# Layer-1 edge gates on the windowed path: dot products moved from VectorE to TensorE, with a lookahead pipeline over PE, ACT and DVE

A Trainium2 kernel in raw Bass, reviewed for correctness before it was run.

## The reference

~~~python
import numpy as np
import jax
import jax.numpy as jnp
def _softmax(x, axis=-1):
    return jax.nn.softmax(x, axis=axis)
def _gelu(x):
    return jax.nn.gelu(x, approximate=True)
def _silu(x):
    return jax.nn.silu(x)
def _sigmoid(x):
    return jax.nn.sigmoid(x)
def _layernorm(x, axis=-1, eps=1e-05):
    m = jnp.mean(x, axis=axis, keepdims=True)
    v = jnp.var(x, axis=axis, keepdims=True)
    return (x - m) / jnp.sqrt(v + eps)
def _scatter_add(tgt, idx, src, axis=0):
    return tgt.at[idx].add(src)
def _segment_sum(src, seg, n):
    return jax.ops.segment_sum(src, seg, n)
kernel_name = 'mk_gnn_preln_d2_gnn_r8_9b3e1d'
def setup_inputs(seed: int=0):
    np.random.seed(seed)
    _w = jnp.asarray
    def _rec_inputs():
        import jax
        import jax.numpy as jnp
        _gk = jax.random.key(seed)
        x = -0.0005121 + 1.001 * jax.random.normal(jax.random.fold_in(_gk, 1), (6250, 64), jnp.float32)
        _s = jax.random.randint(jax.random.fold_in(_gk, 2), (100000,), 0, 6250, jnp.int32)
        _d = jax.random.randint(jax.random.fold_in(_gk, 3), (100000,), 0, 6250, jnp.int32)
        _loop = jnp.arange(6250, dtype=jnp.int32)
        src = jnp.concatenate([_s, _d, _loop])
        dst = jnp.concatenate([_d, _s, _loop])
        _o = jnp.argsort(dst, stable=True)
        src = src[_o]
        dst = dst[_o]
        edge_attr_64 = -2.25437e-05 + 0.999858 * jax.random.normal(jax.random.fold_in(_gk, 12), (206250, 64), jnp.float32)
        edge_weight = jax.random.uniform(jax.random.fold_in(_gk, 14), (206250,), jnp.float32, 0.0, 0.999998)
        node_vec = jax.random.uniform(jax.random.fold_in(_gk, 15), (6250,), jnp.float32, 0.0, 0.999957)
        node_vec1 = jax.random.uniform(jax.random.fold_in(_gk, 16), (6250, 1), jnp.float32, 0.0, 0.999993)
        node_vec1_n2 = jax.random.uniform(jax.random.fold_in(_gk, 17), (6250, 1), jnp.float32, 0.0, 0.999993)
        return (x, src, dst, edge_attr_64, edge_weight, node_vec, node_vec1, node_vec1_n2)
    x, src, dst, edge_attr_64, edge_weight, node_vec, node_vec1, node_vec1_n2 = _rec_inputs()
    def _L0_gnn_setup():
        import jax, jax.numpy as jnp
        import numpy as np
        N_NODES = 6250
        N_EDGES = 50000
        D_IN = 64
        D_OUT = 64
        G_HID = 128
        F_HID = 64
        HEADS = 4
        NEG_SLOPE = 0.2
        def _lrelu(v):
            return jnp.where(v >= 0, v, NEG_SLOPE * v)
        key = jax.random.key(seed)
        ks = jax.random.split(key, 8)
        x = jax.random.normal(ks[0], (N_NODES, D_IN), dtype=jnp.float32)
        edge_index = jax.random.randint(ks[1], (2, N_EDGES), 0, N_NODES, dtype=jnp.int64)
        pos = jax.random.uniform(ks[2], (N_NODES,), dtype=jnp.float32)
        s = 0.05
        gate_w1 = jax.random.normal(ks[3], (HEADS, F_HID, 2 * D_IN), dtype=jnp.float32) * s
        gate_w2 = jax.random.normal(ks[4], (HEADS, 1, F_HID), dtype=jnp.float32) * s
        msg_w1 = jax.random.normal(ks[5], (HEADS, G_HID, 2 * D_IN), dtype=jnp.float32) * s
        msg_w2 = jax.random.normal(ks[6], (HEADS, D_OUT, G_HID), dtype=jnp.float32) * s
        return {'x': x, 'edge_index': edge_index, 'pos': pos, 'gate_w1': gate_w1, 'gate_w2': gate_w2, 'msg_w1': msg_w1, 'msg_w2': msg_w2}
    _L0_gnn_all = _L0_gnn_setup()
    _L0_gnn_in = {k: v for k, v in _L0_gnn_all.items() if k in ('gate_w1', 'gate_w2', 'msg_w1', 'msg_w2')}
    del _L0_gnn_all
    def _L1_gnn_setup():
        import jax, jax.numpy as jnp
        import numpy as np
        N_SRC = 12500
        N_DST = 12500
        E = 125000
        D = 64
        key = jax.random.key(seed)
        ks = jax.random.split(key, 10)
        return {'weight': jax.random.normal(ks[0], (N_SRC, D), jnp.float32) * 0.02, 'review_feat': jax.random.normal(ks[1], (E, D), jnp.float32), 'attn': jax.random.uniform(ks[2], (E,), jnp.float32), 'cj': jax.random.uniform(ks[3], (N_SRC, 1), jnp.float32), 'ci': jax.random.uniform(ks[4], (N_DST, 1), jnp.float32), 'prob_w': jax.random.normal(ks[5], (1, D), jnp.float32) * 0.1, 'review_score_w': jax.random.normal(ks[6], (1, D), jnp.float32) * 0.1, 'review_w': jax.random.normal(ks[7], (D, D), jnp.float32) * 0.1, 'src_idx': jax.random.randint(ks[8], (E,), 0, N_SRC, jnp.int32), 'dst_idx': jax.random.randint(ks[9], (E,), 0, N_DST, jnp.int32)}
    _L1_gnn_all = _L1_gnn_setup()
    _L1_gnn_in = {k: v for k, v in _L1_gnn_all.items() if k in ('prob_w', 'review_score_w', 'review_w')}
    del _L1_gnn_all
    return {'x': x, 'src': src, 'dst': dst, 'edge_attr_64': edge_attr_64, 'edge_weight': edge_weight, 'node_vec': node_vec, 'node_vec1': node_vec1, 'node_vec1_n2': node_vec1_n2, 'L0_gnn_gate_w1': _L0_gnn_in['gate_w1'], 'L0_gnn_gate_w2': _L0_gnn_in['gate_w2'], 'L0_gnn_msg_w1': _L0_gnn_in['msg_w1'], 'L0_gnn_msg_w2': _L0_gnn_in['msg_w2'], 'L1_gnn_prob_w': _L1_gnn_in['prob_w'], 'L1_gnn_review_score_w': _L1_gnn_in['review_score_w'], 'L1_gnn_review_w': _L1_gnn_in['review_w']}
def reference(x, src, dst, edge_attr_64, edge_weight, node_vec, node_vec1, node_vec1_n2, L0_gnn_gate_w1, L0_gnn_gate_w2, L0_gnn_msg_w1, L0_gnn_msg_w2, L1_gnn_prob_w, L1_gnn_review_score_w, L1_gnn_review_w):
    import jax
    import jax.numpy as jnp
    def _L0_gnn_ref(x, edge_index, pos, gate_w1, gate_w2, msg_w1, msg_w2):
        import jax, jax.numpy as jnp
        import numpy as np
        N_NODES = 6250
        N_EDGES = 50000
        D_IN = 64
        D_OUT = 64
        G_HID = 128
        F_HID = 64
        HEADS = 4
        NEG_SLOPE = 0.2
        def _lrelu(v):
            return jnp.where(v >= 0, v, NEG_SLOPE * v)
        row, col = (edge_index[0], edge_index[1])
        e = jnp.concatenate([x[row], x[col]], axis=-1)
        g1 = _lrelu(jnp.einsum('ef,hgf->heg', e, gate_w1))
        alpha = _lrelu(jnp.einsum('heg,hog->heo', g1, gate_w2))
        w_edge = pos[col][None, :, None]
        a = w_edge * jnp.exp(alpha)
        seg = lambda t: jax.ops.segment_sum(t, row, num_segments=N_NODES)
        rowsum = jax.vmap(seg)(a)
        inv = 1.0 / rowsum + 1e-16
        alpha_n = a * inv[:, row]
        m1 = _lrelu(jnp.einsum('ef,hgf->heg', e, msg_w1))
        beta = _lrelu(jnp.einsum('heg,hog->heo', m1, msg_w2))
        out_h = jax.vmap(seg)(alpha_n * beta)
        return jnp.mean(out_h, axis=0)
    def _L1_gnn_ref(weight, review_feat, attn, cj, ci, prob_w, review_score_w, review_w, src_idx, dst_idx):
        import jax, jax.numpy as jnp
        import numpy as np
        N_SRC = 12500
        N_DST = 12500
        E = 125000
        D = 64
        pa = jax.nn.sigmoid(review_feat @ prob_w.T)
        ra = jax.nn.sigmoid(review_feat @ review_score_w.T)
        rf = review_feat @ review_w.T
        h_src = weight[src_idx]
        cj_e = cj[src_idx]
        a = attn[:, None]
        m = (h_src * pa + rf * (ra * a)) * cj_e
        h = jax.ops.segment_sum(m, dst_idx, num_segments=ci.shape[0])
        return h * ci
    edge_index = jnp.stack([src, dst])
    h = jnp.maximum(_layernorm(x, axis=-1), 0.0)
    x = x + _L0_gnn_ref(h, edge_index, node_vec, L0_gnn_gate_w1, L0_gnn_gate_w2, L0_gnn_msg_w1, L0_gnn_msg_w2)
    h = jnp.maximum(_layernorm(x, axis=-1), 0.0)
    x = x + _L1_gnn_ref(h, edge_attr_64, edge_weight, node_vec1, node_vec1_n2, L1_gnn_prob_w, L1_gnn_review_score_w, L1_gnn_review_w, src, dst)
    return x
_drawn_inputs = setup_inputs
def setup_inputs(seed=0):
    import zlib
    import numpy as np
    out = dict(_drawn_inputs(seed))
    spreads = {}
    factors = {}
    for name, (base, spread) in spreads.items():
        noise = np.random.default_rng([zlib.crc32(name.encode()), seed]).standard_normal(out[name].shape)
        drawn = base * np.exp(spread * noise) if base else spread * noise
        out[name] = jnp.asarray(drawn.astype(out[name].dtype))
    for name, factor in factors.items():
        out[name] = (out[name] * factor).astype(out[name].dtype)
    return out
~~~

## The kernel before

This version passed the check below.

Parts that the change does not touch are left out, as marked.

~~~python
import concourse.bass as bass
import numpy as np
from concourse import mybir
from contextlib import ExitStack
F32, F32R, I32 = mybir.dt.float32, mybir.dt.float32r, mybir.dt.int32
ALU = mybir.AluOpType
ACT = mybir.ActivationFunctionType
AX = mybir.AxisListType
P = 128
N = 6250
D = 64
E = 206250
H = 4
NT = -(-N // P)
NP = NT * P
ROWS = NP + P
T = 4
COPIES = 2
B = T * P
NB = 4 * -(-E // (4 * B))
WIN0 = 32
WIN = 128
EP = NB * B
W0 = H * D + H + 1
W1 = 2 * D
NK = 6
NL = 3
CH = 7
NCH = NT // CH
SLOPE = 0.2
EPS = 1e-5
ZW = ROWS * W0 // P // 5
HID = NK * P
WT = HID + 2
NQ = NB // 4
LIST = EP // P
RUN = 16 * P
RUN_BITS = 11
SORT_BITS = RUN_BITS + 7
FIELD = 13
FIELD_MASK = (1 << FIELD) - 1
KEY_ONE = 0x40000000
KEY_LAST = 512.0
assert P * RUN >= EP and RUN == 4 * B and NP <= 1 << FIELD
assert COPIES == 2 and NT % CH == 0 and NB >= 12 and ROWS * W0 % (P * 5) == 0
def gnn(nc, x, src, dst, src_rows, dst_rows, dst_all, edge_attr, edge_weight, node_vec, node_vec1, node_vec1_n2,
        w1, gate_w2, msg_w2, prob_w, score_w, review_w, out):
    ctx = ExitStack()
    with ctx:
        def sb(name, shape, dt=F32):
            return ctx.enter_context(nc.sbuf_tensor(name, shape, dt))
        def pb(name, shape):
            return ctx.enter_context(nc.psum_tensor(name, shape, F32))
        def sem(name):
            return ctx.enter_context(nc.semaphore(name))
        def dram(name, shape, dt=F32):
            return nc.dram_tensor(name, shape, dt, kind="Internal").ap()
# ... lines 58 to 135 left out
        terms_quad = [terms0[0][:, :, :], terms0[1][:, :, :],
                      parts_flat[0][:, 4 * WT + NT * D:4 * WT + NT * D + T * W0].rearrange("p (t w) -> p t w", w=W0),
                      parts_flat[1][:, ZW + NB * T:ZW + NB * T + T * W0].rearrange("p (t w) -> p t w", w=W0)]
        gates_T = parts_flat[1][:, ZW + NB * T + T * W0:ZW + NB * T + T * W0 + 2 * P]
        hot_quad = [equal[0][:, :, :].rearrange("p t e -> p (t e)")[:, m * T * WIN0:(m + 1) * T * WIN0]
                    .rearrange("p (t w) -> p t w", w=WIN0) for m in range(4)]
        summed0 = [src_offset[:, t * W0:(t + 1) * W0] for t in range(T)]
        quad_sum = key_rows[0][:, :, :].rearrange("p t e -> p (t e)").bitcast(F32)[:, 0:W0]
        feat = [ends_T[j][:, 0:T * D].rearrange("p (t d) -> p t d", d=D) for j in range(2)]
        attn = [sb(f"attn{j}", [P, T]) for j in range(2)]
        ends1 = [scaled[j][:, 0:T * (D + 1)].rearrange("p (t d) -> p t d", d=D + 1) for j in range(2)]
        products = hidden[4][:, :].rearrange("p (a t d) -> p a t d", a=2, d=D)
        dots = sb("dots", [P, 2, T])
        gates = sb("gates", [P, 2, T])
        feat_gate = sb("feat_gate", [P, T])
        terms1 = [hidden[j][:, :].rearrange("p (t w) -> p t w", w=W1) for j in range(2)]
        summed1 = [hidden[2 + j][:, :].rearrange("p (t w) -> p t w", w=W1) for j in range(2)]
        ends1_windows = ends1 + [ends[j][:, :, 0:D + 1] for j in range(2)]
        feat_windows = feat + [key_rows[j][:, 0:2, :].rearrange("p t e -> p (t e)").bitcast(F32)
                               .rearrange("p (t d) -> p t d", d=D) for j in range(2)]
        terms1_windows = [hidden[m][:, :].rearrange("p (t w) -> p t w", w=W1) for m in range(4)]
        attn_windows = attn + [sb(f"attn{j}", [P, T]) for j in range(2, 4)]
        src_windows = src_sb + gather_sb
        hot = equal
        window_sum = sb("window_sum", [WIN, W1])
        inverse = sb("inverse", [P, CH, H])
        empty = sb("empty", [P, CH])
        mean = beta_scaled[:, 0:CH * D].rearrange("p (t d) -> p t d", d=D)
        feat_T = beta[0:D, :, :, :].rearrange("p t h d -> p (t h d)")[:, 0:CH * P].rearrange("d (t p) -> d t p", p=P)
        ps_T = pb("ps_T", [P, B])
        ps_hidden = [pb(f"ps_hidden{j}", [P, B]) for j in range(NL)]
        ps_beta = [pb(f"ps_beta{j}", [P, B]) for j in range(2)]
        ps_alpha = pb("ps_alpha", [P, B])
        ps_sum = pb("ps_sum", [P, B])
        alpha_turned = ps_alpha[:, 2 * P:4 * P].rearrange("p (t c r) -> p t c r", c=2, r=WIN0)[:, :, :, 0:2]
        loaded = sem("loaded")
        made = sem("made")
        zeroed = sem("zeroed")
        zeroed1 = sem("zeroed1")
        zeros_set = sem("zeros_set")
        weights_set = sem("weights_set")
        step = sem("step")
        sqrt_in = sem("sqrt_in")
        sqrt_out = sem("sqrt_out")
        tables = sem("tables")
        tables_split = sem("tables_split")
        edge_in = [sem(f"edge_in{j}") for j in range(2)]
# ... lines 183 to 197 left out
        dup_step = sem("dup_step")
        earlier_ready = sem("earlier_ready")
        summed = sem("summed")
        summed_ready = sem("summed_ready")
        scattered = [sem(f"scattered{c}") for c in range(COPIES)]
        part_sum = sem("part_sum")
        part_in = [sem(f"part_in{j}") for j in range(2)]
        part_free = sem("part_free")
        edge_in1 = [sem(f"edge_in1_{j}") for j in range(2)]
        gathered1 = [sem(f"gathered1_{j}") for j in range(2)]
        dot_step = sem("dot_step")
        gates_ready = sem("gates_ready")
        terms1_step = sem("terms1_step")
        dup_step1 = sem("dup_step1")
        summed1_done = sem("summed1_done")
        summed1_ready = sem("summed1_ready")
        scattered1 = [sem(f"scattered1_{t}") for t in range(T)]
        part_in1 = [sem(f"part_in1_{j}") for j in range(2)]
        part_sum1 = sem("part_sum1")
        copies_added = sem("copies_added")
        mean_step = sem("mean_step")
        feat_T_done = sem("feat_T_done")
        feat_T_ready = sem("feat_T_ready")
        review_done = sem("review_done")
        chunk_out = sem("chunk_out")
# ... lines 223 to 289 left out
        def fours(eng, body):
            for m in range(4):
                body(m, 0, m)
            with eng.Fori(1, NB // 4 - 1) as i:
                for m in range(4):
                    body(4 * i + m, i, m)
            for m in range(4):
                body(NB - 4 + m, NB // 4 - 1, m)
        def early(b):
            return isinstance(b, int) and b < 2
        def first_four(b):
            return isinstance(b, int) and b < 4
        def is_last(b):
            return isinstance(b, int) and b == NB - 1
        def is_last_two(b):
            return isinstance(b, int) and b >= NB - 2
        def added(b):
            return 16 * (T // COPIES) * b
        def settle(eng):
            eng.sem_inc(settled, 1)
        def nodes(dram_ap):
            return dram_ap.rearrange("(p t) w -> p t w", p=P)
        def project_bank(t, k):
            return (ps_hidden if t % 2 == 0 else ps_beta)[k]
        def column_bank(t):
            return (ps_T, ps_alpha)[t % 2]
        LAYER0_STEPS = [0]
        LOADS = 15 + H
# ... lines 318 to 331 left out
        TURNS = turns()
# ... lines 333 to 339 left out
        def _(sp):
# ... lines 341 to 345 left out
            sp.dma_start(msg_w2_sb[:, :, :], msg_w2).then_inc(loaded, 16)
            sp.dma_start(dots_w[:, 0, :], prob_w.broadcast_to([P, D])).then_inc(loaded, 16)
            sp.dma_start(dots_w[:, 1, :], score_w.broadcast_to([P, D])).then_inc(loaded, 16)
            sp.dma_start(review_w_sb[:, :], review_w).then_inc(loaded, 16)
            sp.dma_start(w1_near[:, :], w1[0:D, :]).then_inc(loaded, 16)
            sp.dma_start(dst_all_sb, dst_all).then_inc(loaded, 16)
            for a in range(2):
                sp.dma_start(w1_far[a * D:(a + 1) * D, :], w1[D:P, :]).then_inc(loaded, 16)
            sp.dma_start(runs[1][:, 0:LIST].bitcast(I32),
                         dst.rearrange("b p t -> (b p t)").rearrange("(p f) -> p f", p=P)).then_inc(loaded, 16)
            sp.dma_start(runs[0][:, 0:LIST].bitcast(I32),
                         src.rearrange("b p t -> (b p t)").rearrange("(p f) -> p f", p=P)).then_inc(loaded, 16)
            sp.wait_ge(weights_set, 1)
            for h in range(H):
                sp.dma_start(gate_w2_sb[(h % 2) * D:(h % 2 + 1) * D, h // 2, h % 2:h % 2 + 1],
                             gate_w2[h]).then_inc(loaded, 16)
            def load0(b, half, j):
                if not (isinstance(b, int) and b < 2):
                    sp.wait_ge(dup_step, 4 * (b - 1))
                    settle(sp)
                    sp.wait_ge(gathered[j], 128 * half)
                    settle(sp)
                sp.dma_start(src_sb[j][:, :], src[bass.ds(b, 1)]).then_inc(edge_in[j], 16)
                sp.dma_start(dst_sb[j][:, :], dst[bass.ds(b, 1)]).then_inc(edge_in[j], 16)
                sp.dma_start(key_rows[j][:, :, :],
                             src_rows[bass.ds(b, 1)].broadcast_to([P, T, P])).then_inc(edge_in[j], 16)
            def load_index(b, m):
                sp.dma_start(src_windows[m][:, :], by_src_dst[:, bass.ds(b * T, T)]).then_inc(index_in[m], 16)
            def load0_windows(b, quad, m):
                j = m % 2
                if not early(b):
                    sp.wait_ge(hidden_done, NK * (b - 1))
                    settle(sp)
                first = sp.value_load(first_src[0:1, bass.ds(b, 1)], min_val=0, max_val=N)
# ... lines 380 to 438 left out
            def load1(b, half, j):
                if isinstance(b, int) and b < 2:
                    sp.wait_ge(dup_step, 4 * NB)
                    sp.wait_ge(gathered[j], 128 * (NB // 2))
                    sp.wait_ge(hidden_done, NK * NB)
                else:
                    sp.wait_ge(dup_step1, 4 * (b - 1))
                    settle(sp)
                    sp.wait_ge(gathered1[j], 64 * half)
                    settle(sp)
                    sp.wait_ge(terms1_step, 4 * (b - 1))
                    settle(sp)
                sp.dma_start(src_sb[j][:, :], src[bass.ds(b, 1)]).then_inc(edge_in1[j], 16)
# ... lines 452 to 456 left out
            def load1_windows(b, quad, m):
# ... lines 458 to 461 left out
                else:
                    sp.wait_ge(gathered1w[m], 64 * quad)
                    settle(sp)
                    sp.wait_ge(terms1_step, 4 * (b - 3))
                    settle(sp)
                sp.dma_start(src_windows[m][:, :], src[bass.ds(b, 1)]).then_inc(edge_in1w[m], 16)
                sp.dma_start(feat_windows[m][:, :, :], edge_attr[bass.ds(b, 1)]).then_inc(edge_in1w[m], 16)
                sp.dma_start(attn_windows[m][:, :], edge_weight[bass.ds(b, 1)]).then_inc(edge_in1w[m], 16)
            with sp.If(fit):
# ... lines 471 to 665 left out
        def _(act):
# ... lines 667 to 732 left out
            def copy_quad(quad):
                act.wait_ge(summed, quad + 1)
                wait(act, quad_added, 64 * quad)
                nc.scalar.activation(quad_sum[:, :], ps_sum[:, 0:W0], ACT.Copy).then_inc(quad_copied, 1)
            def copy_gates(b):
                act.wait_ge(gates_done, b + 1)
                wait(act, gates_turned, b)
                nc.scalar.activation(gates_T, ps_alpha[:, 0:2 * P], ACT.Copy).then_inc(gates_copied, 1)
            def scale_alpha(b):
                act.wait_ge(gates_turned, b + 1)
                wait(act, alpha_ready, b)
                nc.scalar.activation(alpha_scaled[:, :].rearrange("p (t c r) -> p t c r", c=2, r=2), alpha_turned, ACT.Copy,
                                     scale=SLOPE).then_inc(alpha_scaled_ready, 1)
            def exp_alpha(b):
                act.wait_ge(alpha_ready, b + 1)
                wait(act, weight_ready, b)
                nc.scalar.activation(alpha_exp[:, :, :].rearrange("p t h -> p (t h)"), alpha[:, :],
# ... lines 750 to 770 left out
            def copy_column(t):
                act.wait_ge(h_turned, t + 1)
                if t >= 2:
                    act.wait_ge(projected, 2 * (t - 1))
                nc.scalar.activation(h_T[t % 2][:, :], column_bank(t)[0:D, 0:P], ACT.Copy).then_inc(h_T_ready, 1)
            nc.scalar.activation(w1_high[:, :], w1_far[:, :], ACT.Copy).then_inc(w_high_ready, 1)
            copy_column(0)
            copy_column(1)
            for t in range(NT):
                j = t % 2
                for k, n in enumerate((B, HID - B)):
# ... lines 782 to 784 left out
                    nc.scalar.activation(table_row[j][:, 0, k * B:k * B + n], project_bank(t, k)[:, 0:n],
                                         ACT.Copy).then_inc(high_ready, 1)
                if t + 2 < NT:
                    copy_column(t + 2)
# ... lines 789 to 795 left out
            for n, (k, inward, of, _) in enumerate(TURNS[:-1]):
                for i in range(2):
                    act.wait_ge(sort_turned, 4 * n + i + 1)
                    if inward or k == SORT_BITS:
                        nc.scalar.activation(runs[1 - of][:, i * B:(i + 1) * B], turn_banks[i][:, :],
                                             ACT.Copy).then_inc(sort_moved, 1)
                    else:
                        nc.scalar.activation(runs[1 - of][:, i * B:(i + 1) * B], turn_banks[i][:, :],
                                             ACT.Copy, scale=signs[:, k - RUN_BITS:k - RUN_BITS + 1]).then_inc(sort_moved, 1)
            fit = fits(act)
            with act.If(fit):
# ... lines 807 to 826 left out
            def copy_sum1(b, j):
                act.wait_ge(summed1_done, b + 1)
                if not (isinstance(b, int) and b < 2):
                    for t in range(T):
                        act.wait_ge(scattered1[t], 16 * (b - 1))
                nc.scalar.activation(summed1[j][:, :, :].rearrange("p t w -> p (t w)"), ps_beta[j][:, :],
                                     ACT.Copy).then_inc(summed1_ready, 1)
            def edges1(b, half, j):
                act.wait_ge(dot_step, 4 * b + 4)
                wait(act, terms1_step, 4 * b)
                nc.scalar.activation(gates[:, :, :].rearrange("p a t -> p (a t)"),
                                     dots[:, :, :].rearrange("p a t -> p (a t)"), ACT.Sigmoid).then_inc(gates_ready, 1)
                if not (isinstance(b, int) and b == 0):
                    copy_sum1(b - 1, 1 - j)
            def edges1_windows(b, quad, m):
                act.wait_ge(dot_step, 4 * b + 4)
                wait(act, terms1_step, 4 * b)
                nc.scalar.activation(gates[:, :, :].rearrange("p a t -> p (a t)"),
                                     dots[:, :, :].rearrange("p a t -> p (a t)"), ACT.Sigmoid).then_inc(gates_ready, 1)
                if m == 0 and not first_four(b):
                    copy_window(quad - 1)
            def copy_window(quad):
                act.wait_ge(summed1_done, 4 * quad + 4)
                wait(act, window_added, 16 * quad)
                nc.scalar.activation(window_sum[:, :], ps_beta[0][0:WIN, 0:W1], ACT.Copy).then_inc(window_copied, 1)
            with act.If(fit):
                fours(act, edges1_windows)
                copy_window(NB // 4 - 1)
            with act.Else():
                blocks(act, edges1)
                copy_sum1(NB - 1, 1)
            for c in range(NCH):
                act.wait_ge(feat_T_done, c + 1)
                wait(act, review_done, c)
                nc.scalar.activation(feat_T[:, 0:4, :].rearrange("d t p -> d (t p)"), ps_hidden[0][0:D, :],
                                     ACT.Copy).then_inc(feat_T_ready, 1)
                nc.scalar.activation(feat_T[:, 4:CH, :].rearrange("d t p -> d (t p)"), ps_hidden[1][0:D, 0:(CH - 4) * P],
                                     ACT.Copy).then_inc(feat_T_ready, 1)
        @block.vector
        def _(dve):
            def link(ins):
                LAYER0_STEPS[0] += 1
                ins.then_inc(step, 1)
                dve.wait_ge(step, LAYER0_STEPS[0])
            nc.vector.memset(zeros, 0.0).then_inc(zeros_set, 1)
            nc.vector.memset(gate_w2_sb[:, :, :], 0.0).then_inc(weights_set, 1)
            for m in range(4):
                link(nc.vector.memset(terms_quad[m][:, :, W0 - 1:W0], 1.0))
            def norm(n):
                def wide(k):
                    return stat[:, k, :].unsqueeze(2).broadcast_to([P, NT, D])
                link(nc.vector.tensor_reduce(out=stat[:, 0, :], in_=x_sb[:, :, :], axis=AX.X, op=ALU.add))
                link(nc.vector.tensor_scalar(stat[:, 0, :], stat[:, 0, :], 1.0 / D, None, ALU.mult))
                link(nc.vector.tensor_tensor(centered[:, :, :], x_sb[:, :, :], wide(0), ALU.subtract))
                link(nc.vector.tensor_tensor(squares, centered[:, :, :], centered[:, :, :], ALU.mult))
                link(nc.vector.tensor_reduce(out=stat[:, 1, :], in_=squares, axis=AX.X, op=ALU.add))
                nc.vector.tensor_scalar(stat[:, 1, :], stat[:, 1, :], 1.0 / D, EPS, ALU.mult, ALU.add).then_inc(sqrt_in, 1)
                dve.wait_ge(sqrt_out, n)
                link(nc.vector.reciprocal(stat[:, 3, :], stat[:, 2, :]))
# ... lines 886 to 893 left out
            def find_targets(b, j, keys, here, before_equal, before_target):
# ... lines 895 to 899 left out
                nc.vector.tensor_tensor(earlier[:, :, :], equal[j][:, :, :].bitcast(F32),
                                        before[:, :].unsqueeze(1).broadcast_to([P, T, P]), ALU.mult).then_inc(here, 1)
                dve.wait_ge(here, 4 * b + 2)
                nc.vector.tensor_reduce(out=earlier_max[:, :], in_=earlier[:, :, :], axis=AX.X,
# ... lines 904 to 907 left out
            def turn_ends(b, j):
                dve.wait_ge(transposed, b + 1)
                wait(dve, hidden_done, NK * (b - 1))
                nc.vector.tensor_copy(ends_T[j][:, :], ps_T[:, :]).then_inc(ends_ready, 1)
            def rectify_chunk(b, k):
                dve.wait_ge(scaled_ready, NK * b + k + 1)
                if not (isinstance(b, int) and b == 0):
                    dve.wait_ge(second_done, NK * (b - 1) + k + 1)
                nc.vector.tensor_tensor(hidden[k][:, :], scaled[k % NL][:, :], ps_hidden[k % NL][:, :],
                                        ALU.max).then_inc(hidden_ready, 1)
            def rectify_beta(b, half):
                dve.wait_ge(beta_scaled_ready, 2 * b + half + 1)
# ... lines 920 to 923 left out
            def weigh_beta(b, j):
                dve.wait_ge(beta_ready, 2 * b + 2)
                dve.wait_ge(weight_ready, b + 1)
                nc.vector.tensor_tensor(
                    terms0[j][:, :, 0:H * D].rearrange("p t (h d) -> p t h d", h=H), beta[:, :, :, :],
                    terms0[j][:, :, H * D:H * D + H].unsqueeze(3).broadcast_to([P, T, H, D]),
                    ALU.mult).then_inc(terms_ready, 1)
            def targets0(b, j):
                def before_equal():
# ... lines 933 to 943 left out
            def edges0(b, half, j):
# ... lines 945 to 958 left out
                nc.vector.tensor_tensor(alpha[:, :], alpha_scaled[:, :], ps_alpha[:, 0:T * H],
                                        ALU.max).then_inc(alpha_ready, 1)
                targets0(b, j)
                rectify_chunk(b, 4)
# ... lines 963 to 965 left out
                nc.vector.tensor_tensor(terms0[j][:, :, H * D:H * D + H], alpha_exp[:, :, :],
                                        ends[j][:, :, 2 * D:2 * D + 1].broadcast_to([P, T, H]),
                                        ALU.mult).then_inc(weight_ready, 1)
                rectify_chunk(b, 5)
                if not is_last(b):
                    turn_ends(b + 1, 1 - j)
            def match_near(b, half, j):
                dve.wait_ge(window_in[j], 48 * (half + 1))
                wait(dve, hidden_done, NK * (b - 1))
                nc.vector.tensor_scalar(ends_hot[j][D:P, :], dst_rows_sb[j][D:P, :, :].rearrange("p t e -> p (t e)"),
                                        window[j][D:P, HID:HID + 1].bitcast(F32), None,
                                        ALU.is_equal).then_inc(hot_T_ready, 1)
            def rectify_chunk_windows(b, k):
                dve.wait_ge(scaled_ready, NK * b + k + 1)
                if not (isinstance(b, int) and b == 0):
                    if k < 2:
# ... lines 982 to 1151 left out
            dve.wait_ge(ends_step, 5)
            nc.vector.tensor_reduce(out=reach[:, 0:1], in_=reach[:, 1:7], axis=AX.X, op=ALU.max).then_inc(reach_ready, 1)
            def field_of(bank, shift):
                tiles = bank[:, :].bitcast(I32).rearrange("p (c q) -> p q c", q=P)[:, 0:NQ, :]
# ... lines 1156 to 1220 left out
            def edges1(b, half, j):
# ... lines 1222 to 1233 left out
                dve.wait_ge(edge_in1[j], 80 * (half + 1))
                wait(dve, dot_step, 4 * b)
                for a in range(2):
                    nc.vector.tensor_tensor(products[:, a, :, :], feat[j][:, :, :],
                                            dots_w[:, a, :].unsqueeze(1).broadcast_to([P, T, D]),
                                            ALU.mult).then_inc(dot_step, 1)
                wait(dve, gates_ready, b)
                for a in range(2):
                    dve.wait_ge(dot_step, 4 * b + 1 + a)
                    nc.vector.tensor_reduce(out=dots[:, a, :], in_=products[:, a, :, :], axis=AX.X,
                                            op=ALU.add).then_inc(dot_step, 1)
                find_targets(b, j, dst_sb, dup_step1, before_equal, before_target)
                dve.wait_ge(gates_ready, b + 1)
                nc.vector.tensor_tensor(feat_gate[:, :], gates[:, 1, :], attn[j][:, :], ALU.mult).then_inc(terms1_step, 1)
                dve.wait_ge(gathered1[j], 64 * (half + 1))
                if not (isinstance(b, int) and b < 2):
                    dve.wait_ge(summed1_done, b - 1)
                nc.vector.tensor_tensor(terms1[j][:, :, 0:D], ends1[j][:, :, 0:D],
                                        gates[:, 0, :].unsqueeze(2).broadcast_to([P, T, D]), ALU.mult).then_inc(terms1_step, 1)
                dve.wait_ge(terms1_step, 4 * b + 2)
                nc.vector.tensor_tensor(feat_gate[:, :].unsqueeze(2), feat_gate[:, :].unsqueeze(2),
                                        ends1[j][:, :, D:D + 1], ALU.mult).then_inc(terms1_step, 1)
                dve.wait_ge(terms1_step, 4 * b + 3)
                nc.vector.tensor_tensor(terms1[j][:, :, D:W1], feat[j][:, :, :],
                                        feat_gate[:, :].unsqueeze(2).broadcast_to([P, T, D]), ALU.mult).then_inc(terms1_step, 1)
            def edge_gates(b, quad, m):
                dve.wait_ge(edge_in1w[m], 48 * (quad + 1))
                wait(dve, dot_step, 4 * b)
                for a in range(2):
                    nc.vector.tensor_tensor(products[:, a, :, :], feat_windows[m][:, :, :],
                                            dots_w[:, a, :].unsqueeze(1).broadcast_to([P, T, D]),
                                            ALU.mult).then_inc(dot_step, 1)
                wait(dve, gates_ready, b)
                for a in range(2):
                    dve.wait_ge(dot_step, 4 * b + 1 + a)
                    nc.vector.tensor_reduce(out=dots[:, a, :], in_=products[:, a, :, :], axis=AX.X,
                                            op=ALU.add).then_inc(dot_step, 1)
            def edges1_windows(b, quad, m):
                edge_gates(b, quad, m)
                if not early(b):
                    dve.wait_ge(summed1_done, b - 1)
                nc.vector.tensor_tensor(hot[m % 2][:, :, :], columns[:, :].unsqueeze(1).broadcast_to([P, T, WIN]),
                                        offset[:, bass.ds(b * T, T)].unsqueeze(2).broadcast_to([P, T, WIN]),
                                        ALU.is_equal).then_inc(hot_ready, 1)
                dve.wait_ge(gates_ready, b + 1)
                nc.vector.tensor_tensor(feat_gate[:, :], gates[:, 1, :], attn_windows[m][:, :], ALU.mult).then_inc(terms1_step, 1)
                dve.wait_ge(gathered1w[m], 64 * (quad + 1))
                nc.vector.tensor_tensor(terms1_windows[m][:, :, 0:D], ends1_windows[m][:, :, 0:D],
                                        gates[:, 0, :].unsqueeze(2).broadcast_to([P, T, D]), ALU.mult).then_inc(terms1_step, 1)
                dve.wait_ge(terms1_step, 4 * b + 2)
                nc.vector.tensor_tensor(feat_gate[:, :].unsqueeze(2), feat_gate[:, :].unsqueeze(2),
                                        ends1_windows[m][:, :, D:D + 1], ALU.mult).then_inc(terms1_step, 1)
                dve.wait_ge(terms1_step, 4 * b + 3)
                nc.vector.tensor_tensor(terms1_windows[m][:, :, D:W1], feat_windows[m][:, :, :],
                                        feat_gate[:, :].unsqueeze(2).broadcast_to([P, T, D]), ALU.mult).then_inc(terms1_step, 1)
            with dve.If(fit):
                fours(dve, edges1_windows)
            with dve.Else():
                blocks(dve, edges1)
            def add_copies(c):
                q = parts[c % 2]
                dve.wait_ge(part_in1[c % 2], 64 * (c // 2 + 1))
                nc.vector.tensor_tensor(q[:, 0, :, 0:W1], q[:, 0, :, 0:W1], q[:, 1, :, 0:W1], ALU.add).then_inc(copies_added, 1)
                dve.wait_ge(part_sum1, c + 1)
                dve.wait_ge(copies_added, 2 * c + 1)
                nc.vector.tensor_tensor(q[:, 0, :, 0:W1], q[:, 0, :, 0:W1], q[:, 2, :, 0:W1], ALU.add).then_inc(copies_added, 1)
                dve.wait_ge(copies_added, 2 * c + 2)
            def finish_chunk(c, add):
                q = parts[c % 2]
                if add:
# ... lines 1304 to 1307 left out
                nc.vector.tensor_tensor(mean[:, :, :], q[:, 0, :, 0:D],
                                        ps_sum[:, 0:CH * D].rearrange("p (t d) -> p t d", t=CH), ALU.add).then_inc(mean_step, 1)
                dve.wait_ge(mean_step, c + 1)
                nc.vector.tensor_tensor(mean[:, :, :], mean[:, :, :],
                                        ci_sb[:, c * CH:(c + 1) * CH].unsqueeze(2).broadcast_to([P, CH, D]),
                                        ALU.mult).then_inc(part_free, 1)
                dve.wait_ge(part_free, NCH + c + 1)
                nc.vector.tensor_tensor(x_sb[:, c * CH:(c + 1) * CH, :], x_sb[:, c * CH:(c + 1) * CH, :],
                                        mean[:, :, :], ALU.add).then_inc(chunk_out, 1)
                dve.wait_ge(chunk_out, c + 1)
            with dve.If(fit):
# ... lines 1319 to 1324 left out
        def _(pe):
# ... lines 1326 to 1331 left out
            def first_product(b, k, j):
                if k == 0:
                    pe.wait_ge(ends_ready, b + 1)
                wait(pe, hidden_ready, NK * b + k + 1 - NL)
                nc.tensor.matmul(ps_hidden[k % NL][:, :], w1_sb[:, k * P:(k + 1) * P], ends_T[j][:, :],
                                 start=True, stop=True).then_inc(hidden_done, 1)
            def turn_far(b, quad, m):
                pe.wait_ge(gathered0[m], 64 * (quad + 1))
# ... lines 1340 to 1345 left out
            def first_product_windows(b, k, half, j):
                if k == 0:
                    pe.wait_ge(ends_hot_ready, b + 1)
                    pe.wait_ge(hot_T_ready, b + 1)
                    pe.wait_ge(window_in[j], 48 * (half + 1))
                wait(pe, hidden_ready, NK * b + k + 1 - NL)
                o = ps_hidden[k % NL][:, :]
                nc.tensor.matmul(o, w1_high[:, k * P:(k + 1) * P], ends_parts[j][:, :], start=True, stop=False)
                nc.tensor.matmul(o, window[j][:, k * P:(k + 1) * P], ends_hot[j][:, :],
                                 start=False, stop=True).then_inc(hidden_done, 1)
            def second_product(b, k):
                pe.wait_ge(hidden_ready, NK * b + k + 1)
                if k == 0:
                    wait(pe, alpha_ready, b)
                if k == 2:
                    wait(pe, beta_ready, 2 * b)
# ... lines 1362 to 1369 left out
            def sum_tile(b, t, j):
# ... lines 1371 to 1374 left out
                nc.tensor.matmul(ps_sum[:, 0:W0], equal[j][:, t, :].bitcast(F32), terms0[j][:, t, :],
                                 start=True, stop=True).then_inc(summed, 1)
            def gate_product(b):
                pe.wait_ge(hidden_ready, NK * b + 2)
                wait(pe, gates_copied, b)
                for f in range(2):
# ... lines 1381 to 1465 left out
            nc.tensor.matmul(ps_sum[:, 0:NB], ones[:, :], first_dst[:, :], start=True,
                             stop=True).then_inc(firsts_spread, 1)
            def turn_column(t):
                wait(pe, h_T_ready, t - 1)
                nc.tensor.transpose(column_bank(t)[0:D, 0:P], centered[:, t, :], ident[:, :]).then_inc(h_turned, 1)
            pe.wait_ge(step, STEPS_TABLE0 - 2)
            pe.wait_ge(w_low_ready, 2)
            for t in range(NT):
# ... lines 1474 to 1478 left out
                for k, n in enumerate((B, HID - B)):
                    wait(pe, low_ready, 2 * (t - 2) + k + 1)
                    nc.tensor.matmul(project_bank(t, k)[:, 0:n], h_T[t % 2][:, :], w1_near[:, k * B:k * B + n],
                                     start=True, stop=True).then_inc(projected, 1)
            def turn_run(of, steps):
                pe.wait_ge(sort_step, steps)
# ... lines 1485 to 1491 left out
            pe.wait_ge(spread_in, 5)
            nc.tensor.matmul(ps_sum[:, :], beta_scaled[:, 4 * P:5 * P], beta_scaled[:, 0:4 * P], start=True, stop=True).then_inc(quads_spread, 1)
            pe.wait_ge(reach_ready, 1)
            nc.tensor.transpose(ps_alpha[0:1, 0:P], reach[:, 0:1], ident[:, :]).then_inc(reach_turned, 1)
            fit = fits(pe)
            with pe.If(fit):
# ... lines 1498 to 1508 left out
                    sum_tile(NB - 1, t, 1)
            def edges1(b, half, j):
                pe.wait_ge(terms1_step, 4 * b + 4)
                pe.wait_ge(dup_step1, 4 * b + 1)
                if isinstance(b, int) and b < 2:
                    pe.wait_ge(beta_ready, 2 * NB)
                else:
                    pe.wait_ge(summed1_ready, b - 1)
                for t in range(T):
                    last = nc.tensor.matmul(ps_beta[j][:, t * W1:(t + 1) * W1], equal[j][:, t, :].bitcast(F32), terms1[j][:, t, :],
                                            start=True, stop=True)
                last.then_inc(summed1_done, 1)
            def edges1_windows(b, quad, m):
                pe.wait_ge(terms1_step, 4 * b + 4)
                pe.wait_ge(hot_ready, b + 1)
                if m == 0:
                    if first_four(b):
                        pe.wait_ge(beta_ready, 2 * NB)
                    else:
                        pe.wait_ge(window_copied, quad)
                for t in range(T):
                    last = nc.tensor.matmul(ps_beta[0][0:WIN, 0:W1], hot[m % 2][:, t, :].bitcast(F32), terms1_windows[m][:, t, :],
                                            start=(m == 0 and t == 0), stop=(m == 3 and t == T - 1))
                last.then_inc(summed1_done, 1)
            with pe.If(fit):
                fours(pe, edges1_windows)
            with pe.Else():
                blocks(pe, edges1)
            def project_sums(c, added):
                if added:
                    pe.wait_ge(copies_added, 2 * c + 2)
                else:
                    pe.wait_ge(part_in1[c % 2], 16 * (c // 2 + 1))
                wait(pe, feat_T_ready, 2 * c)
                for t in range(CH):
                    last = nc.tensor.transpose(ps_hidden[t // 4][0:D, (t % 4) * P:(t % 4 + 1) * P],
                                               parts[c % 2][:, 0, t, D:W1], ident[:, :])
                last.then_inc(feat_T_done, 1)
# ... lines 1547 to 1558 left out
NORM_STEPS = 8
STEPS_TABLE0 = 4 + NORM_STEPS + 2
STEPS_TABLE1 = STEPS_TABLE0 + 6 * NCH + NORM_STEPS + 2
def kernel(x, src, dst, edge_attr_64, edge_weight, node_vec, node_vec1, node_vec1_n2, L0_gnn_gate_w1,
# ... lines 1563 to 1588 left out
    args = [nc.dram_tensor(k, a.shape, mybir.dt.from_np(a.dtype), kind="ExternalInput").ap() for k, a in arrays.items()]
    out = nc.dram_tensor("out", (NP, D), F32, kind="ExternalOutput").ap()
# ... lines 1591 to 1594 left out
~~~

## The change

The two per-edge dot products of layer 1 (`prob_w` and `score_w`) leave VectorE, where they cost two wide multiplies and two reductions per block. TensorE now transposes the edge features two tiles at a time, ScalarE copies them to SBUF, and a small matmul against the block-diagonal `dots_pair` gives all the dots of a block. ScalarE applies the sigmoid straight from PSUM into a four-deep `gates_quad`. Transposes run two blocks ahead and dots one block ahead, so VectorE only builds the one-hot matrix and the terms.

~~~diff
--- before.py
+++ after.py
@@ -144,8 +144,11 @@
         feat = [ends_T[j][:, 0:T * D].rearrange("p (t d) -> p t d", d=D) for j in range(2)]
         attn = [sb(f"attn{j}", [P, T]) for j in range(2)]
         ends1 = [scaled[j][:, 0:T * (D + 1)].rearrange("p (t d) -> p t d", d=D + 1) for j in range(2)]
         products = hidden[4][:, :].rearrange("p (a t d) -> p a t d", a=2, d=D)
+        dots_pair = sb("dots_pair", [P, 2 * T])
+        turned_feat = [hidden[4 + j][:, 0:2 * P] for j in range(2)]
+        gates_quad = beta_scaled[:, 0:8 * T].rearrange("p (m t a) -> p m t a", t=T, a=2)
         dots = sb("dots", [P, 2, T])
         gates = sb("gates", [P, 2, T])
         feat_gate = sb("feat_gate", [P, T])
         terms1 = [hidden[j][:, :].rearrange("p (t w) -> p t w", w=W1) for j in range(2)]
@@ -166,8 +169,10 @@
         ps_hidden = [pb(f"ps_hidden{j}", [P, B]) for j in range(NL)]
         ps_beta = [pb(f"ps_beta{j}", [P, B]) for j in range(2)]
         ps_alpha = pb("ps_alpha", [P, B])
         ps_sum = pb("ps_sum", [P, B])
+        ps_feat = ps_hidden[0:2]
+        ps_dots = [ps_hidden[2], ps_alpha]
         alpha_turned = ps_alpha[:, 2 * P:4 * P].rearrange("p (t c r) -> p t c r", c=2, r=WIN0)[:, :, :, 0:2]
         loaded = sem("loaded")
         made = sem("made")
         zeroed = sem("zeroed")
@@ -206,8 +211,13 @@
         edge_in1 = [sem(f"edge_in1_{j}") for j in range(2)]
         gathered1 = [sem(f"gathered1_{j}") for j in range(2)]
         dot_step = sem("dot_step")
         gates_ready = sem("gates_ready")
+        pair_set = sem("pair_set")
+        pair_in = sem("pair_in")
+        feat_turned = sem("feat_turned")
+        feat_copied = sem("feat_copied")
+        dots_done = sem("dots_done")
         terms1_step = sem("terms1_step")
         dup_step1 = sem("dup_step1")
         summed1_done = sem("summed1_done")
         summed1_ready = sem("summed1_ready")
@@ -298,8 +308,10 @@
         def early(b):
             return isinstance(b, int) and b < 2
         def first_four(b):
             return isinstance(b, int) and b < 4
+        def is_after(b, n):
+            return isinstance(b, int) and b >= n
         def is_last(b):
             return isinstance(b, int) and b == NB - 1
         def is_last_two(b):
             return isinstance(b, int) and b >= NB - 2
@@ -358,8 +370,13 @@
             sp.wait_ge(weights_set, 1)
             for h in range(H):
                 sp.dma_start(gate_w2_sb[(h % 2) * D:(h % 2 + 1) * D, h // 2, h % 2:h % 2 + 1],
                              gate_w2[h]).then_inc(loaded, 16)
+            sp.wait_ge(pair_set, 1)
+            for t in range(2):
+                for a, w in enumerate((prob_w, score_w)):
+                    sp.dma_start(dots_pair[t * D:(t + 1) * D, 2 * t + a:2 * t + a + 1],
+                                 w.rearrange("o d -> d o")).then_inc(pair_in, 16)
             def load0(b, half, j):
                 if not (isinstance(b, int) and b < 2):
                     sp.wait_ge(dup_step, 4 * (b - 1))
                     settle(sp)
@@ -837,20 +854,34 @@
                 nc.scalar.activation(gates[:, :, :].rearrange("p a t -> p (a t)"),
                                      dots[:, :, :].rearrange("p a t -> p (a t)"), ACT.Sigmoid).then_inc(gates_ready, 1)
                 if not (isinstance(b, int) and b == 0):
                     copy_sum1(b - 1, 1 - j)
+            def copy_feat(b, m):
+                act.wait_ge(feat_turned, b + 1)
+                if not early(b):
+                    act.wait_ge(dots_done, b - 1)
+                nc.scalar.activation(turned_feat[m % 2], ps_feat[m % 2][:, 0:2 * P], ACT.Copy).then_inc(feat_copied, 1)
+            def squash_dots(b, m):
+                act.wait_ge(dots_done, b + 1)
+                if not first_four(b):
+                    act.wait_ge(terms1_step, 4 * (b - 3))
+                nc.scalar.activation(gates_quad[:, m, :, :].rearrange("p t a -> p (t a)"), ps_dots[m % 2][:, 0:2 * T],
+                                     ACT.Sigmoid).then_inc(gates_ready, 1)
             def edges1_windows(b, quad, m):
-                act.wait_ge(dot_step, 4 * b + 4)
-                wait(act, terms1_step, 4 * b)
-                nc.scalar.activation(gates[:, :, :].rearrange("p a t -> p (a t)"),
-                                     dots[:, :, :].rearrange("p a t -> p (a t)"), ACT.Sigmoid).then_inc(gates_ready, 1)
+                if not is_after(b, NB - 2):
+                    copy_feat(b + 2, m)
+                if not is_after(b, NB - 1):
+                    squash_dots(b + 1, (m + 1) % 4)
                 if m == 0 and not first_four(b):
                     copy_window(quad - 1)
             def copy_window(quad):
                 act.wait_ge(summed1_done, 4 * quad + 4)
                 wait(act, window_added, 16 * quad)
                 nc.scalar.activation(window_sum[:, :], ps_beta[0][0:WIN, 0:W1], ACT.Copy).then_inc(window_copied, 1)
             with act.If(fit):
+                copy_feat(0, 0)
+                copy_feat(1, 1)
+                squash_dots(0, 0)
                 fours(act, edges1_windows)
                 copy_window(NB // 4 - 1)
             with act.Else():
                 blocks(act, edges1)
@@ -869,8 +900,9 @@
                 ins.then_inc(step, 1)
                 dve.wait_ge(step, LAYER0_STEPS[0])
             nc.vector.memset(zeros, 0.0).then_inc(zeros_set, 1)
             nc.vector.memset(gate_w2_sb[:, :, :], 0.0).then_inc(weights_set, 1)
+            nc.vector.memset(dots_pair[:, :], 0.0).then_inc(pair_set, 1)
             for m in range(4):
                 link(nc.vector.memset(terms_quad[m][:, :, W0 - 1:W0], 1.0))
             def norm(n):
                 def wide(k):
@@ -1255,32 +1287,20 @@
                                         ends1[j][:, :, D:D + 1], ALU.mult).then_inc(terms1_step, 1)
                 dve.wait_ge(terms1_step, 4 * b + 3)
                 nc.vector.tensor_tensor(terms1[j][:, :, D:W1], feat[j][:, :, :],
                                         feat_gate[:, :].unsqueeze(2).broadcast_to([P, T, D]), ALU.mult).then_inc(terms1_step, 1)
-            def edge_gates(b, quad, m):
-                dve.wait_ge(edge_in1w[m], 48 * (quad + 1))
-                wait(dve, dot_step, 4 * b)
-                for a in range(2):
-                    nc.vector.tensor_tensor(products[:, a, :, :], feat_windows[m][:, :, :],
-                                            dots_w[:, a, :].unsqueeze(1).broadcast_to([P, T, D]),
-                                            ALU.mult).then_inc(dot_step, 1)
-                wait(dve, gates_ready, b)
-                for a in range(2):
-                    dve.wait_ge(dot_step, 4 * b + 1 + a)
-                    nc.vector.tensor_reduce(out=dots[:, a, :], in_=products[:, a, :, :], axis=AX.X,
-                                            op=ALU.add).then_inc(dot_step, 1)
             def edges1_windows(b, quad, m):
-                edge_gates(b, quad, m)
                 if not early(b):
                     dve.wait_ge(summed1_done, b - 1)
                 nc.vector.tensor_tensor(hot[m % 2][:, :, :], columns[:, :].unsqueeze(1).broadcast_to([P, T, WIN]),
                                         offset[:, bass.ds(b * T, T)].unsqueeze(2).broadcast_to([P, T, WIN]),
                                         ALU.is_equal).then_inc(hot_ready, 1)
                 dve.wait_ge(gates_ready, b + 1)
-                nc.vector.tensor_tensor(feat_gate[:, :], gates[:, 1, :], attn_windows[m][:, :], ALU.mult).then_inc(terms1_step, 1)
+                nc.vector.tensor_tensor(feat_gate[:, :], gates_quad[:, m, :, 1], attn_windows[m][:, :],
+                                        ALU.mult).then_inc(terms1_step, 1)
                 dve.wait_ge(gathered1w[m], 64 * (quad + 1))
                 nc.vector.tensor_tensor(terms1_windows[m][:, :, 0:D], ends1_windows[m][:, :, 0:D],
-                                        gates[:, 0, :].unsqueeze(2).broadcast_to([P, T, D]), ALU.mult).then_inc(terms1_step, 1)
+                                        gates_quad[:, m, :, 0:1].broadcast_to([P, T, D]), ALU.mult).then_inc(terms1_step, 1)
                 dve.wait_ge(terms1_step, 4 * b + 2)
                 nc.vector.tensor_tensor(feat_gate[:, :].unsqueeze(2), feat_gate[:, :].unsqueeze(2),
                                         ends1_windows[m][:, :, D:D + 1], ALU.mult).then_inc(terms1_step, 1)
                 dve.wait_ge(terms1_step, 4 * b + 3)
@@ -1517,9 +1537,29 @@
                 for t in range(T):
                     last = nc.tensor.matmul(ps_beta[j][:, t * W1:(t + 1) * W1], equal[j][:, t, :].bitcast(F32), terms1[j][:, t, :],
                                             start=True, stop=True)
                 last.then_inc(summed1_done, 1)
+            def turn_feat(b, quad, m):
+                pe.wait_ge(edge_in1w[m], 48 * (quad + 1))
+                if not early(b):
+                    pe.wait_ge(feat_copied, b - 1)
+                for g in range(2):
+                    last = nc.tensor.transpose(ps_feat[m % 2][:, g * P:(g + 1) * P],
+                                               feat_windows[m][:, 2 * g:2 * g + 2, :].rearrange("p t d -> p (t d)"), ident[:, :])
+                last.then_inc(feat_turned, 1)
+            def dot_product(b, m):
+                pe.wait_ge(feat_copied, b + 1)
+                if not early(b):
+                    pe.wait_ge(gates_ready, b - 1)
+                for g in range(2):
+                    last = nc.tensor.matmul(ps_dots[m % 2][:, 2 * T * g // 2:2 * T * (g + 1) // 2],
+                                            turned_feat[m % 2][:, g * P:(g + 1) * P], dots_pair[:, 0:T], start=True, stop=True)
+                last.then_inc(dots_done, 1)
             def edges1_windows(b, quad, m):
+                if not is_after(b, NB - 2):
+                    turn_feat(b + 2, quad + (m + 2) // 4, (m + 2) % 4)
+                if not is_after(b, NB - 1):
+                    dot_product(b + 1, (m + 1) % 4)
                 pe.wait_ge(terms1_step, 4 * b + 4)
                 pe.wait_ge(hot_ready, b + 1)
                 if m == 0:
                     if first_four(b):
@@ -1530,8 +1570,14 @@
                     last = nc.tensor.matmul(ps_beta[0][0:WIN, 0:W1], hot[m % 2][:, t, :].bitcast(F32), terms1_windows[m][:, t, :],
                                             start=(m == 0 and t == 0), stop=(m == 3 and t == T - 1))
                 last.then_inc(summed1_done, 1)
             with pe.If(fit):
+                pe.wait_ge(hidden_ready, NK * NB)
+                pe.wait_ge(alpha_ready, NB)
+                pe.wait_ge(pair_in, 64)
+                turn_feat(0, 0, 0)
+                turn_feat(1, 0, 1)
+                dot_product(0, 0)
                 fours(pe, edges1_windows)
             with pe.Else():
                 blocks(pe, edges1)
             def project_sums(c, added):
~~~

## The check

The check is the build for the chip, then a run in the instruction-level simulator with its race detector on. The run must end, and the outputs must be finite and agree with the reference within bounds. The ways it can end:

A. it passes
B. a data race: two accesses to the same memory (SBUF, PSUM or DRAM) that nothing orders, a PSUM bank conflict among them
C. a semaphore race: a wait that different increments can meet, or an increment or clear that is not ordered with a wait and can change what the wait sees
D. deadlock or hang: instructions wait on each other for ever, whether the build finds the cycle, the simulator stops, or the run times out
E. NaN or inf turns up in an output or on the way
F. wrong values: finite, but they differ from the reference by more than the check allows
G. a read of memory that was never written or still holds another tile's data, or an access out of bounds
H. the build refuses the kernel: no space, an operand or instruction that the hardware rules do not allow, or a check of the builder such as low-precision accumulation
I. the chip stops the program with an error

## The review, before the run

**Layout.** `dots_pair[t*D:(t+1)*D, 2*t+a]` makes columns 0..3 block diagonal. `dot_product` writes columns 4g..4g+3, so column 2·(2g+t)+a matches the `(t a)` view of `gates_quad`. Gate 0 still scales the source row and gate 1 the attention. `dots_pair` is zeroed (`pair_set`), loaded by four DMAs (4·16 = 64), and PE waits `pair_in, 64`. Both matmuls into a dot bank use `start=True` as single groups on disjoint columns, which keeps the data. This is safe.

**Trip counts.** NB = 404. `turn_feat` runs for 0, 1, then b+2 up to NB-1. `dot_product` and `squash_dots` run for 0, then b+1 up to NB-1. `copy_feat` matches `turn_feat`. The quad index `quad + (m+2)//4` is right at m = 2 and 3.

**PSUM.**
- `ps_feat[m%2]`: turn(b) waits `feat_copied, b-1`, so copy(b-2) is done.
- `ps_dots`: dot(b) waits `gates_ready, b-1`, so squash(b-2) is done.
- Entry from layer 0 is closed by `hidden_ready, NK*NB` and `alpha_ready, NB`.
- `project_sums` reuses `ps_hidden` after PE has waited `feat_copied` up to NB.

**SBUF across engines.**
- `turned_feat` (`hidden[4]`, `hidden[5]`): copy(b) waits `dots_done, b-1`. Layer 0's PE reads come earlier in PE order.
- `gates_quad[m]`: squash(b) waits `terms1_step, 4*(b-3)`, so block b-4 is finished.
- `gates_quad` shares `beta_scaled` with `mean`. ACT should reach it only after the second norm's square root, which follows layer 0's use of `mean`. That line is not shown, but DVE's `sqrt_out` wait requires it.
- `feat_windows`: SP reloads after `terms1_step, 4*(b-3)`. The chain gates_ready, dots_done, feat_copied, feat_turned puts PE's read before it.
- DVE lost its own `edge_in1w` wait, but the same chain covers `attn_windows`.

**Deadlock.** PE body b runs turn(b+2), dot(b+1), sum(b). ACT runs copy(b+2), squash(b+1), and `copy_window` at m = 0. At b = 4q, `copy_window(q-1)` needs sum(4q-1), which is already issued, and sum(4q) needs that copy. No cycle appears.

**Least trusted place: `feat_gate`.** It stays a single buffer.
- Step 4 of block b-1 reads it and raises `terms1_step` to 4b. Step 1 of block b overwrites it.
- Before the change, step 1 waited `gates_ready, b+1`, and ACT gave that only after `wait(act, terms1_step, 4 * b)`. The read was therefore known to be complete.
- `squash_dots(b)` now waits only for 4(b-3), twelve steps less.
- `summed1_done, b-1` proves only 4(b-1). DVE's last own wait, before step 4, is 4b-1. The removed `dot_step` waits no longer add a cross-engine trip.
- At b = 10, step 4 of block 9 raises the count to 40. Block 10's step 1 is sure of 39 from DVE's own wait and 36 from `summed1_done`; ACT's own `terms1_step` wait is for only 28. No semaphore shows that the read finished.

Only VectorE queue order separates the two accesses, with one `hot` instruction between. In a streaming pipeline the values would probably survive. A detector that takes order from semaphores would report a write against an unfinished read.

The surrounding code treats same-engine reuse as needing a wait. `dve.wait_ge(chunk_out, c + 1)` protects `mean` from the next chunk and has no visible read-after-write purpose. `wait(dve, dot_step, 4 * b)` did the same for `products`. The Trainium skill's VectorE page says the drain between instructions is not a data-visibility fence, but its measurements are of read-after-write. The doubt is whether the detector exempts write-after-read on one engine.

**Minor.** `dots_pair` adds 32 bytes per partition to a crowded SBUF. The `[64,1]` transposed loads are small but legal. fp32 transpose and dots are numerically harmless.

A 0.37, B 0.50, C 0.02, D 0.03, E 0.01, F 0.02, G 0.02, H 0.03, I 0.00

Forecast: B

## The result

The version failed with a data race.

~~~text
RaceCondition: Single-core race (core 0)
WRITE(feat_gate) without proper synchronization with prior op READ(feat_gate) which is DVE instruction #6476, but this WRITE is only synchronized with DVE instructions through #6475.
Prior Instruction I-6488 : DVE TensorTensor wait:S[terms1_step]>=3 out=[dt.float32@work_set+64:[[4096, 128], [128, 4], [1, 64]]] in=[dt.float32@ends2_set:[[516, 128], [1, 256]], dt.float32@feat_gate_set:[[4, 128], [1, 4], [0, 64]]] op=AluOpType.mult  update:S[terms1_step]++1
Current Instruction I-6491 : DVE TensorTensor wait:S[gates_ready]>=2 out=[dt.float32@feat_gate_set:[[4, 128], [1, 4]]] in=[dt.float32@beta_scaled_set+9:[[1024, 128], [2, 4]], dt.float32@attn1_set:[[4, 128], [1, 4]]] op=AluOpType.mult  update:S[terms1_step]++1
~~~

## The repair

A later version passed the same check. Against the failing version:

~~~diff
--- before.py
+++ after.py
@@ -1289,18 +1289,19 @@
                 nc.vector.tensor_tensor(terms1[j][:, :, D:W1], feat[j][:, :, :],
                                         feat_gate[:, :].unsqueeze(2).broadcast_to([P, T, D]), ALU.mult).then_inc(terms1_step, 1)
             def edges1_windows(b, quad, m):
                 if not early(b):
                     dve.wait_ge(summed1_done, b - 1)
                 nc.vector.tensor_tensor(hot[m % 2][:, :, :], columns[:, :].unsqueeze(1).broadcast_to([P, T, WIN]),
                                         offset[:, bass.ds(b * T, T)].unsqueeze(2).broadcast_to([P, T, WIN]),
                                         ALU.is_equal).then_inc(hot_ready, 1)
                 dve.wait_ge(gates_ready, b + 1)
+                wait(dve, terms1_step, 4 * b)
                 nc.vector.tensor_tensor(feat_gate[:, :], gates_quad[:, m, :, 1], attn_windows[m][:, :],
                                         ALU.mult).then_inc(terms1_step, 1)
                 dve.wait_ge(gathered1w[m], 64 * (quad + 1))
                 nc.vector.tensor_tensor(terms1_windows[m][:, :, 0:D], ends1_windows[m][:, :, 0:D],
                                         gates_quad[:, m, :, 0:1].broadcast_to([P, T, D]), ALU.mult).then_inc(terms1_step, 1)
                 dve.wait_ge(terms1_step, 4 * b + 2)
                 nc.vector.tensor_tensor(feat_gate[:, :].unsqueeze(2), feat_gate[:, :].unsqueeze(2),
                                         ends1_windows[m][:, :, D:D + 1], ALU.mult).then_inc(terms1_step, 1)
                 dve.wait_ge(terms1_step, 4 * b + 3)
~~~

## Why

**The buffer.** `feat_gate` is one `[P, T]` tile used by every block. In each trip of VectorE's `edges1_windows`, step 1 writes it, step 3 rewrites it in place, and step 4 reads it to fill `terms1_windows[m][:, :, D:W1]`. Each step raises `terms1_step` by one. Step 1 of block b must therefore not run until step 4 of block b-1 has finished, which is `terms1_step` at 4b.

**What ordered it before.** DVE had no wait of its own on `terms1_step` at 4b; its `dot_step` waits in `edge_gates`, on multiplies issued after that read, also ordered it. Step 1 waits `dve.wait_ge(gates_ready, b + 1)`. ScalarE raised `gates_ready` only after `wait(act, terms1_step, 4 * b)`. That wait protected the single `gates` tile, but it also carried the order for `feat_gate` through ACT and back.

**What the change removed.** `gates_quad` has four slots, so `squash_dots` needs only `act.wait_ge(terms1_step, 4 * (b - 3))`, and no `terms1_step` wait for the first four blocks. `feat_gate` was left with one slot. The guard was relaxed to suit one buffer while another relied on it, and the `dot_step` waits that also gave the order went with `edge_gates`.

**The tool's pair, counted out.**
- The prior instruction waits `S[terms1_step]>=3`. That is `4 * b + 3` at b = 0, so it is step 4 of block 0.
- The current one waits `S[gates_ready]>=2`, which is b + 1 at b = 1. Its inputs are `beta_scaled_set+9` (slot m = 1 at offset 8, gate 1) and `attn1_set`. It is step 1 of block 1.
- At b = 1, `early(b)` skips the `summed1_done` wait and `first_four(b)` skips the `terms1_step` wait in `squash_dots`. DVE's last relevant knowledge is its own wait for 3, which proves step 3.
- That fits "only synchronized with DVE instructions through #6475", with the read at #6476: exactly one instruction short.

This is the first trip where it can occur, because block 0 has no earlier block. Later trips have the same gap. From b = 2, `summed1_done` at b-1 proves only 4(b-1), and DVE's own wait proves 4b-1.

**The repair.** The one added line, `wait(dve, terms1_step, 4 * b)`, stands directly before step 1. On this path all increments of `terms1_step` come from DVE's four steps, so 4b needs the completion of step 4 of block b-1. At b = 1 the wait is for 4, which the read itself must raise.

It cures the missing order rather than hiding the report, since the write now waits for the read's completion. It cannot deadlock, because the increments come from instructions earlier in the same queue. ACT's looser wait stays, so the lookahead is kept. The repair diff has no other lines, and the repaired version passed. The transposes, PSUM reuse, `turned_feat` and `gates_quad` therefore needed no change for this check.

**Not settled.** The body of the helper `wait` is not shown; its use implies that it orders by the value given. What the added wait costs in time is not shown. A second `feat_gate` slot might also work, with waits adjusted to match (not run).

## On a chip

Nothing shown settles this for a write after a read. The Trainium skill's VectorE page measures stale data for a same-engine read after write with no wait and says that one intervening DVE operation removes it; here the code places the `hot` comparison between the read and the write on VectorE's in-order queue, so harm on a chip looks unlikely. That is an inference, and no run on a chip is shown.

## The review in hindsight

The review was right in letter and cause. The deciding step was to ask what else the old ACT wait had protected: "ACT gave that only after `wait(act, terms1_step, 4 * b)`", set against the new `4*(b-3)` while "It stays a single buffer". It then listed the remaining waits that could order the two and found DVE's own wait at 4b-1, one step short, which is the gap the tool reports.

Its arithmetic at b = 10 is right, and the gap there is the same one step. The first failing trip is b = 1, where fewer waits have to be counted. `if not early(b)` drops the `summed1_done` wait and `if not first_four(b)` drops the `terms1_step` wait in `squash_dots`, leaving only DVE's wait for 3 against the 4 that is needed. Starting at the first trip that reuses the buffer would have given the wait values in the tool's message.

It left open whether the detector exempts a write after a read on one engine. The run answers that for this pair: it does not.

## What to carry to other kernels

When a wait is loosened because one buffer gains slots, list every other buffer whose order ran through that wait, including those on an engine that never waited for itself. For a single-slot scratch tile in the same loop, check that some remaining wait before its rewrite still reaches the full count. In this run the race detector did not take queue order on one engine as ordering a write after a read, even with an instruction between them. Do the count at the first trip that reuses the buffer, where waits that early trips skip are missing, and again at a later trip.
